# A change to a kernel

A Trainium2 kernel in raw Bass. Each change is traced through the code before it is run; then its result is given, and at the end why.

## The inputs

From the reference program:

~~~python
kernel_name = 'mk_seq_preln_d2_jaxref_r8_6e454f'
~~~

The reference program's inputs, by name, type and shape:

~~~text
L0_attn_x: float32 [8, 512, 128]
L0_attn_Wq: float32 [128, 128]
L0_attn_bq: float32 [128]
L0_attn_Wk: float32 [128, 128]
L0_attn_bk: float32 [128]
L0_attn_Wv: float32 [128, 128]
L0_attn_bv: float32 [128]
L0_attn_Wo: float32 [128, 128]
L0_attn_bo: float32 [128]
L0_attn_W1: float32 [128, 512]
L0_attn_b1: float32 [512]
L0_attn_W2: float32 [512, 128]
L0_attn_b2: float32 [128]
L0_attn_g1: float32 [128]
L0_attn_beta1: float32 [128]
L0_attn_g2: float32 [128]
L0_attn_beta2: float32 [128]
L0_ffn_Wr: float32 [128, 16]
L0_ffn_br: float32 [16]
L0_ffn_W1: float32 [16, 128, 512]
L0_ffn_b1: float32 [16, 512]
L0_ffn_W2: float32 [16, 512, 128]
L0_ffn_b2: float32 [16, 128]
L1_attn_w_qkv: float32 [384, 128]
L1_attn_b_qkv: float32 [384]
L1_attn_w1_write: float32 [64, 128]
L1_attn_w2_write: float32 [64, 128]
L1_attn_w1_read: float32 [64, 128]
L1_attn_w2_read: float32 [64, 128]
L1_attn_w_out: float32 [128, 128]
L1_attn_b_out: float32 [128]
L1_attn_decay_logits: float32 [16]
L1_attn_bias_scale: float32 [16]
L1_ffn_router_w: float32 [8, 128]
L1_ffn_w1: float32 [8, 512, 128]
L1_ffn_b1: float32 [8, 512]
L1_ffn_w2: float32 [8, 128, 512]
L1_ffn_b2: float32 [8, 128]
~~~

## The kernel

This version passes the check below. Parts that the changes do not touch are left out, as marked.

~~~python
from contextlib import ExitStack
import numpy as np
import concourse.bass as bass
from concourse import mybir
F32 = mybir.dt.float32
BF16 = mybir.dt.bfloat16
I32 = mybir.dt.int32
ALU = mybir.AluOpType
ACT = mybir.ActivationFunctionType
AX_X = mybir.AxisListType.X
P = 128
D = 128
B, S = 8, 512
T = S // P
H = 16
HD = D // H
# ... lines 17 to 21 left out
PARTS = 3
PAIRS = PARTS * PARTS
STACK = PAIRS * HD
NG = B * T
TOK = NG * P
CH = 2
# ... lines 28 to 30 left out
def sem(signal):
    return signal[0]
def per_turn(signal):
    return signal[1]
def turn(signal, i, n):
    return signal[0], i * signal[1] + (n + signal[2])
# ... lines 37 to 64 left out
def widen(ap, n):
    k = len(ap.shape)
    return ap.unsqueeze(k).to_broadcast(list(ap.shape) + [n])
def build(nc, ins, out):
    ctx = ExitStack()
    with ctx:
        def sb(name, shape, dt=F32):
            return ctx.enter_context(nc.sbuf_tensor(name, shape, dt))
        def dram(name, shape, dt):
            return nc.dram_tensor(name, shape, dt).ap()
        X = sb("X", [P, B * T, D])
# ... lines 76 to 79 left out
        XN = sb("XN", [P, T, D])
        YN = sb("YN", [P, T, D])
        YT = sb("YT", [P, S])
# ... lines 83 to 86 left out
        common = dict(X=X, ident=ident, half=half, eps=eps, pad=pad, XN=XN, YN=YN, YT=YT, stat=stat, mv=mv, ve=ve, rstd=rstd)
        for tag in ("L0", "L1"):
            common[f"{tag}_loads"] = ctx.enter_context(nc.semaphore(f"{tag}_loads"))
            common[f"{tag}_put"] = [ctx.enter_context(nc.semaphore(f"{tag}_put{u}")) for u in range(1 if tag == "L0" else 2)]
# ... lines 91 to 96 stand in the diff
                W1 = inner.enter_context(nc.sbuf_tensor(f"{tag}_W1", [P, E, F + FC + D], F32))
                W2 = inner.enter_context(nc.sbuf_tensor(f"{tag}_W2", [P, E, FC, D], F32))
# ... lines 99 to 104 stand in the diff
        @block.sync
        def _(sp):
            rows = ins["x"].rearrange("(n p) d -> p n d", p=P)
            for n in range(2):
                sp.dma_start(c["X"][:, n * T:(n + 1) * T, :], rows[:, n * T:(n + 1) * T, :]).then_inc(loaded, 16)
# ... lines 110 to 117 left out
def spread(rows):
    return rows[:, :].unsqueeze(1).to_broadcast([rows.shape[0], H, S])
# ... lines 120 to 131 left out
def norm_root(pool, c, norm, i, j):
    pool.wait_ge(*turn(norm["mean"], i, (j + 1) * T))
    pool.wait_ge(*turn(norm["out"], i, j * T))
    pool.tensor_tensor(c["ve"][:, :], c["mv"][:, :, 1], c["eps"][:, :], ALU.add).then_inc(sem(norm["eps_added"]), 1)
    pool.wait_ge(*turn(norm["eps_added"], i, j + 1))
    pool.tensor_tensor(c["rstd"][:, :], c["ve"][:, :], c["half"][:, :], ALU.pow).then_inc(sem(norm["rstd"]), 1)
# ... lines 138 to 150 left out
        act.activation(dst(t), src(t), ACT.Identity, scale=c["rstd"][:, t:t + 1], bias=c["ns"][:, t:t + 1]
                       ).then_inc(sem(norm["out"]), 1)
# ... lines 153 to 157 left out
def stack_left(sp, stack, parts_d, signal, first):
    _, n, columns = stack.shape
    src = parts_d.rearrange("a (d h) s -> (a d) (h s)", h=H)[:, first * columns:(first + n) * columns]
    sp.dma_start(stack, src.unsqueeze(1).to_broadcast([src.shape[0], PARTS, n * columns])).then_inc(sem(signal), 16)
def stack_right(sp, stack, parts_d, signal, first):
    rows, n, columns = stack.shape
    src = parts_d.rearrange("b (d h) s -> d b (h s)", h=H)[:, :, first * columns:(first + n) * columns]
    for a in range(PARTS):
        at = a * rows // PARTS
        sp.dma_start(stack[at:at + rows // PARTS], src).then_inc(sem(signal), 16)
class Route:
    def __init__(self, nc, ctx, c, tag, E):
        def sb(name, shape, dt=F32):
            return ctx.enter_context(nc.sbuf_tensor(f"{tag}_{name}", shape, dt))
        self.nc, self.tag, self.E, self.first = nc, tag, E, tag == "L0"
        self.x, self.ident, self.eps, self.half = c["X"], c["ident"], c["eps"], c["half"]
        self.put = c[f"{tag}_put"]
        self.NT = CH * NG + E - 1
        self.wr = sb("wr", [P, E])
        self.br = sb("br", [P, E])
        self.stat = sb("rstat", [P, T, 6])
        self.mv = sb("rmv", [P, T, 2])
# ... lines 180 to 186 stand in the diff
        self.dest = sb("dest", [P, NG, CH], I32)
        self.origin = sb("origin", [P, E])
        self.cursor = sb("cursor", [P, E])
        self.column = sb("column", [P, 2])
        self.XT = sb("XT", [P, S]) if self.first else c["YT"]
        self.NB = len(self.put)
        self.XN = sb("XN", [P, self.NB, T, CH, ROW])
# ... lines 194 to 197 left out
        self.eq2 = sb("eq2", [P, CH, T, E])
        self.choice = sb("choice", [P, CH, T, E])
        self.both = sb("both", [P, T, E], BF16)
        self.red = sb("red", [P, 4, T])
        self.place = sb("place", [P, CH, T])
        self.place_i = sb("place_i", [P, self.NB, CH, T], I32)
# ... lines 204 to 218 left out
        self.counted, self.listed, self.listed_t, self.listing, self.spread, self.t_made = self.flags
        self.x_d = nc.dram_tensor(f"{tag}_xd", [E * CAP, ROW], F32).ap()
        self.y_d = nc.dram_tensor(f"{tag}_yd", [CH * TOK + (self.NT + E) * P, D], F32).ap()
# ... lines 222 to 233 left out
        self.turned, self.copied, self.logits = sig("r_turned"), sig("r_copied"), sig("r_logits")
        self.steps, self.exped, self.ranked = sig("r_steps", self.STEPS), sig("r_exped"), sig("r_ranked")
        self.go = sig("r_go")
    def constants(self, pool, made):
        exact = dict(allow_small_or_imprecise_dtypes=True)
        E = self.E
        pool.iota(self.desc[:, :, :], pattern=[[0, T], [-1, E]], base=E, channel_multiplier=0, **exact).then_inc(made, 1)
        pool.iota(self.dest[:, :, :], pattern=[[P, NG], [TOK, CH]], base=0, channel_multiplier=1).then_inc(made, 1)
        pool.iota(self.origin[:, :], pattern=[[CAP, E]], base=0, channel_multiplier=0, **exact).then_inc(made, 1)
        pool.iota(self.cursor[:, :], pattern=[[CAP, E]], base=0, channel_multiplier=0, **exact).then_inc(made, 1)
        pool.iota(self.column[:, 0:1], pattern=[[0, 1]], base=0, channel_multiplier=1, **exact).then_inc(made, 1)
        pool.iota(self.column[:, 1:2], pattern=[[0, 1]], base=0, channel_multiplier=P, **exact).then_inc(made, 1)
        pool.memset(self.ones[:, :], 1.0).then_inc(made, 1)
        pool.memset(self.tri[:, :], 1.0).then_inc(made, 1)
        pool.wait_ge(made, 8)
        pool.affine_select(out=self.tri[:, :], in_=self.tri[:, :], compare_op=ALU.is_gt, fill=0.0,
                           base=0, pattern=[[1, P]], channel_multiplier=-1).then_inc(made, 1)
# ... lines 251 to 263 left out
    def root(self, pool, i):
# ... lines 265 to 287 left out
    def weigh(self, pe, i, bank):
        E = self.E
# ... lines 290 to 298 left out
    def rank(self, pe, i, bank):
        E = self.E
# ... lines 301 to 308 left out
    def choose(self, dve, i, part, bank):
# ... lines 310 to 325 left out
        if part == "a":
            self.n = 0
            raw = bank[:, 0:T * E].rearrange("p (t e) -> p t e", e=E)
# ... lines 329 to 385 left out
    def table(self, dve, list_bank, spread_bank):
# ... lines 387 to 397 left out
        src, s = 0, 1
        while s < E:
            dst = 2 if src == 1 else 1
            step(dve.tensor_tensor(self.tiles[:, dst, E:], self.tiles[:, src, E:], self.tiles[:, src, E - s:E + E - s], ALU.add))
            src, s = dst, 2 * s
# ... lines 403 to 438 left out
def layer0_attention(nc, ins, c, r, expert_w1, expert_w2):
    with ExitStack() as ctx:
        def sb(name, shape, dt=F32):
            return ctx.enter_context(nc.sbuf_tensor(f"a_{name}", shape, dt))
# ... lines 443 to 446 left out
        def flag(name):
            flags.append(r.ctx.enter_context(nc.semaphore(f"a_{name}")))
            return flags[-1]
# ... lines 450 to 455 left out
        X, XN, YN, YT, ident = c["X"], c["XN"], c["YN"], c["YT"], c["ident"]
# ... lines 457 to 466 left out
        part = sb("part", [P, 2, PARTS, S], BF16)
        w1_rows = expert_w1[:, :, :].rearrange("p e f -> p (e f)")
# ... lines 469 to 480 left out
        PT = w2_rows.rearrange("p (j k s) -> p j k s", k=2, s=S)
# ... lines 482 to 499 left out
        PV = ctx.enter_context(nc.psum_tensor("a_PV", [P, S], F32))
# ... lines 501 to 504 left out
        norm, tail_norm = norm_signals(sig, 2), norm_signals(lambda name, per: sig("t" + name, per), 1)
        norm.update(negated=sig("norm_negated", 2), shift=sig("norm_shift", 2))
        tail_norm.update(negated=sig("tnorm_negated"), shift=sig("tnorm_shift"))
        c = dict(c, ns=sb("ns", [P, T]))
        turned, yT = sig("turned"), sig("yT")
# ... lines 510 to 517 left out
        summed, high, rest, mid, low = (sig(name, 2) for name in ("summed", "high", "rest", "mid", "low"))
# ... lines 519 to 528 left out
        r_made, blanked, cleared = flag("r_made"), flag("blanked"), flag("cleared")
# ... lines 530 to 550 left out
        FIRST = [("turned", 1, 0)] + [("projected", 1, n) for n in range(4)] + [("v", 1, 0)]
        SECOND = [use for u in range(UNITS) for use in pieces(u, False, False, True, False)]
        ROOMS = [PC, PV, TB, ST[:, 0, :], ST[:, 1, :]] + [FB[n][:, :] for n in range(BANKS)]
        opening = dict(zip(FIRST + SECOND, [None] * len(ROOMS) + FIRST + SECOND))
        bank_of = {use: ROOMS[k % len(ROOMS)] for k, use in enumerate(FIRST + SECOND)}
# ... lines 556 to 597 left out
        def low_of(eng, i, z):
            eng.wait_ge(*turn(mid, i, z + 1))
            eng.tensor_tensor(part[:, z, 2, :], rot[:, z, 1, :], part[:, z, 1, :], ALU.subtract
                               ).then_inc(sem(low), 1)
# ... lines 602 to 751 left out
        def _(act):
            prime(act, signals[1::3])
            act.wait_ge(firsts, 16 * FIRSTS)
            def evacuate(use, i, PC=PC):
                kind, batch, n = use
# ... lines 757 to 1009 left out
        def _(pe):
# ... lines 1011 to 1013 left out
            def front(prev, use, i):
                if prev[use]:
                    kind, batch, n = prev[use]
                    pe.wait_ge(*turn(readers[kind][0], i + batch, readers[kind][1](n)))
            def piece(use, i, prev, PC=PC):
                kind, batch, n = use
# ... lines 1020 to 1163 left out
            values(B - 1, NQ - 1, 3)
            turn_values(B - 1, NQ - 1)
            for use in LAST:
# ... lines 1167 to 1172 stand in the diff
KR1 = IR + PAIRS * PAST
NEG = -1.0e30
def layer1_attention(nc, ins, c, r, expert_w1, expert_w2):
    with ExitStack() as ctx:
        def sb(name, shape, dt=F32):
            return ctx.enter_context(nc.sbuf_tensor(f"c_{name}", shape, dt))
# ... lines 1179 to 1182 left out
        def flag(name):
            flags.append(r.ctx.enter_context(nc.semaphore(f"c_{name}")))
            return flags[-1]
        NQ = H // QUAD
        HALF = 64
        NEWTON = 3
        UQ = QUAD + 1
        SPOTS = 8
        BUFFERS = 4
        X, XN, ident = c["X"], c["XN"], c["ident"]
# ... lines 1193 to 1201 left out
        dec = sb("dec", [P, 4, H])
        bias = sb("bias", [P, H])
        ramp = sb("ramp", [P, P + 4])
        table_of_decays = sb("table", [P, H, P])
        expo = sb("expo", [P, 4, H])
# ... lines 1207 to 1210 left out
        part = sb("part", [P, BUFFERS, PARTS, S], BF16)
        length = sb("length", [P, 2, T * H])
        guess = sb("guess", [P, 2, T * H])
        power = sb("power", [P, 2, T * H])
        three_halves = sb("three_halves", [P, 2, T * H])
        halved = sb("halved", [P, 2, T * H], I32)
        raw = sb("raw", [P, 2, S])
        rem = sb("rem", [P, 2, S])
        QS = sb("QS", [P, H, QC], BF16)
# ... lines 1220 to 1222 left out
        V = sb("V", [P, T, H * (HD + 1) + 32 - HD - 1])
        values_of = V[:, :, 0:H * (HD + 1)].rearrange("p t (h e) -> p t h e", e=HD + 1)
# ... lines 1225 to 1227 left out
        MD = sb("MD", [P, T, H])
        M = sb("M", [P, T, H])
        parted = sb("parted", [P, T, 2 * QUAD], BF16)
        less = sb("less", [P, 2, S], BF16)
# ... lines 1232 to 1237 stand in the diff
        flat = LP[0][:, :, :].rearrange("p t n -> p (t n)")
        LQ = flat[:, 0:6 * LINES].rearrange("p (t n) -> p t n", n=LINES)
        LK = flat[:, 6 * LINES:(6 + T) * LINES].rearrange("p (t n) -> p t n", n=LINES)
# ... lines 1241 to 1246 left out
        r_d = nc.dram_tensor("c_r", [PARTS, LINES, S], BF16).ap()
        w_d = nc.dram_tensor("c_w", [PARTS, LINES, S], BF16).ap()
        rd_d = nc.dram_tensor("c_rd", [PARTS, LINES, QC], BF16).ap()
        wd_d = nc.dram_tensor("c_wd", [PARTS, LINES, S], BF16).ap()
# ... lines 1251 to 1255 left out
        PV = ctx.enter_context(nc.psum_tensor("c_PV", [P, S], F32))
        TB = ctx.enter_context(nc.psum_tensor("c_TB", [P, S], F32))
        SPANS = [(0, 0, S), (S, 2 * P, S), (S + 2 * P, 3 * P, S)]
        PIECES = [(r_d, 0, S), (w_d, 0, S), (wd_d, 0, S), (rd_d, P, S), (rd_d, P + S, 2 * P)]
        IN = [2, 3, 0, 1, 2]
        weights, made, table_made, made2 = flag("weights"), flag("made"), flag("table_made"), flag("made2")
        norm = norm_signals(sig, 1)
        turned, xT = sig("turned"), sig("xT")
        made_qk, projected = sig("made_qk", 2), sig("projected", 2)
        high, mid, rest, low = sig("high", 2), sig("mid", 2), sig("rest", 2), sig("low", 2)
        valued, vdone, vplaced = sig("valued"), sig("vdone"), sig("vplaced")
        pointed, points = sig("pointed", 8), sig("points", 8)
        product, crossed, squared = sig("product", 4), sig("crossed", 2), sig("squared", 2)
        summed, root, unit = sig("summed", 4), sig("root", 4), sig("unit", 2)
        newton = sig("newton", 4 * NEWTON)
        decayed = sig("decayed", 4)
        lined, lraw = sig("lined", 5), sig("lraw", 5)
        lhigh, lmid, lrest, lthird = sig("lhigh", 5), sig("lmid", 5), sig("lrest", 5), sig("lthird", 5)
        stored = [sig("stored0", 16 * 4), sig("stored1", 16 * 2), sig("stored2", 16 * 2), sig("stored3", 16)]
# ... lines 1275 to 1277 left out
        logit, inc_decayed, diag = sig("logit", 4 * H), sig("inc_decayed", H), sig("diag", H)
        maxed = sig("maxed", 4 * H, 4)
# ... lines 1280 to 1282 left out
        pv, pvcopied, pvturned, inv = sig("pv", NQ), sig("pvcopied", NQ), sig("pvturned", NQ), sig("inv", NQ)
        attn = sig("attn", NQ, 2)
        at_turned, attT, wo, biased, added = sig("at_turned"), sig("attT"), sig("wo"), sig("biased"), sig("added")
# ... lines 1286 to 1291 stand in the diff
        LATE.update({10 + n: [("line", n)] for n in range(5)})
        TAIL = {1: [("at", 0)], 2: [("wo", 0)]}
        ROUTE = {15: [("r_turned", 0)], 18: [("r_logits", 0)]}
        RANK = {6: [("r_ranked", 0)]}
        CHOICES = {(3, 1): 'cd', (3, 2): 'e', (3, 3): 'f'}
# ... lines 1297 to 1303 left out
        readers = {"turned": (xT, lambda n: 1), "qk": (projected, lambda n: n + 1), "v": (vdone, lambda n: 1),
                   "points": (points, lambda n: n + 1), "line": (lraw, lambda n: n + 1), "at": (attT, lambda n: 1),
# ... lines 1306 to 1315 left out
        OPEN = ([("turned", 1, 0)] + [("points", 1, n) for n in range(8)] + [("qk", 1, 0), ("qk", 1, 1), ("v", 1, 0)]
                + [("line", 1, n) for n in range(5)])
        NEXT = [use for p in range(SPOTS * NQ) for use in pieces(p, False, False, True, False)]
        ROOMS = [PV, INC, DIAG, PAST31, PAST2, TB, ST[:, 0, :], ST[:, 1, :]]
        opening = dict(zip(OPEN, [None] * len(ROOMS) + OPEN))
        opening.update(zip(NEXT, [OPEN[-1]] + NEXT))
        bank_of = {use: ROOMS[k % len(ROOMS)] for k, use in enumerate(OPEN)}
# ... lines 1323 to 1325 left out
        def turns(eng, run):
# ... lines 1327 to 1331 left out
            run(B - 1, True, False, False, True, order_of(True, False, False, True, ("pv", -1, NQ - 1)))
        def next_quad(i, g, k=1):
# ... lines 1334 to 1339 stand in the diff
        def _(sp):
            sp.dma_start(WQ[:, :], ins["c_qkv"]).then_inc(weights, 16)
# ... lines 1342 to 1346 left out
            sp.dma_start(dec[:, 0, :], ins["c_decay"].partition_broadcast(P)).then_inc(weights, 16)
# ... lines 1348 to 1352 left out
            sp.dma_start(rd_d[:, :, 0:P].rearrange("a p s -> p a s"), QS[0:LINES, 0:PARTS, 0:P]).then_inc(weights, 16)
            sp.wait_ge(weights, 16 * NW)
            def hold():
                sp.sem_inc(sem(passed), 1)
# ... lines 1357 to 1369 left out
            def store_lines(n):
# ... lines 1371 to 1373 left out
                for k, (dst, at, width) in enumerate(PIECES):
                    sp.wait_ge(*turn(lthird, n, k + 1))
                    store_parts_of(sp, dst, part[:, IN[k]], at, 0, width, stored[IN[k]])
            def lines_stored(n, z):
                for s in ((stored[2], stored[3]) if z == 0 else (stored[0], stored[1], stored[2])):
# ... lines 1379 to 1393 left out
                sp.wait_ge(*turn(scored, i, UQ * (g + 1)))
                hold()
# ... lines 1396 to 1401 stand in the diff
            lines_stored(0, 0)
            stack_points(0, 0)
# ... lines 1404 to 1454 left out
        def _(pool):
# ... lines 1456 to 1478 left out
            def shape_table():
                pool.wait_ge(table_made, 7 + H)
                pool.affine_select(out=table_of_decays[:, :, :], in_=table_of_decays[:, :, :], compare_op=ALU.is_gt,
                                   fill=0.0, base=0, pattern=[[0, H], [-1, P]], channel_multiplier=1).then_inc(made, 1)
            def bias_tokens(i):
                pool.wait_ge(*turn(added, i, 0))
                pool.tensor_tensor(XB[:, :, :], X[:, bass.ds(i * T, T), :], over(bo[:, :], 1, T), ALU.add
                                   ).then_inc(sem(biased), 1)
            def rest_of(i, z):
                pool.wait_ge(*turn(high, i, z + 1))
                pool.wait_ge(*turn(lmid, i, 0))
                pool.wait_ge(*turn(lthird, i, 0))
                pool.tensor_tensor(rem[:, z, :], raw[:, z, :], part[:, z, 0, :], ALU.subtract).then_inc(sem(rest), 1)
            def low_of(i, z):
                pool.wait_ge(*turn(mid, i, z + 1))
                pool.tensor_tensor(part[:, z, 2, :], rem[:, z, :], part[:, z, 1, :], ALU.subtract).then_inc(sem(low), 1)
            def put(i, ns):
# ... lines 1496 to 1560 stand in the diff
            bias_tokens(B - 2)
            put(B - 4, range(CH * T))
            r.table_constants(pool)
            bias_tokens(B - 1)
            r.root(pool, B - 2)
            put(B - 3, range(CH * T))
            put(B - 2, range(4))
            r.root(pool, B - 1)
            put(B - 2, range(4, CH * T))
            put(B - 1, range(CH * T))
        @block.scalar
        def _(act):
            prime(act, signals[1::3])
            def start_table():
                act.wait_ge(weights, 16 * NW)
                act.wait_ge(table_made, 1)
# ... lines 1577 to 1582 stand in the diff
                act.activation(table_of_decays[:, h, :], ramp[:, 0:P], ACT.Exp, scale=dec[:, 3, h:h + 1]).then_inc(table_made, 1)
            def evacuate(use, i, PV=PV):
                kind, batch, n = use
                b = i + batch
                if kind == "turned":
                    act.wait_ge(*turn(turned, b, 1))
                    act.wait_ge(*turn(valued, b, 0))
                    act.activation(XT[:, 1:S + 1], PV[:, :], ACT.Copy).then_inc(sem(xT), 1)
                elif kind == "qk":
                    act.wait_ge(*turn(made_qk, b, n + 1))
                    act.wait_ge(*turn(lrest, b, 0))
                    if n == 0:
                        act.activation(raw[:, 0, :], PV[:, :], ACT.Identity, scale=float(HD) ** -0.5, bias=qcol[:, 0:1]
                                       ).then_inc(sem(projected), 1)
                    else:
                        act.activation(raw[:, 1, :], PV[:, :], ACT.Identity, bias=cols[:, 1:2]).then_inc(sem(projected), 1)
                    act.wait_ge(*turn(projected, b, n + 1))
                    act.wait_ge(*turn(stored[n], b, 0))
                    act.activation(part[:, n, 0, :], raw[:, n, :], ACT.Copy).then_inc(sem(high), 1)
                elif kind == "points":
                    act.wait_ge(*turn(pointed, b, n + 1))
                    act.wait_ge(*turn(lined, b, 0) if n < T else turn(product, b, 0))
                    act.activation(LP[n // T][:, n % T, :], PV[:, 0:4 * LINES], ACT.Copy).then_inc(sem(points), 1)
# ... lines 1606 to 1611 stand in the diff
                    act.wait_ge(*turn(stored[IN[n]], b, (0, 0, 16 * 3, 16, 16)[n]))
                    act.activation(part[0:LINES, IN[n], 0, 0:width], raw[0:LINES, n % 2, 0:width], ACT.Copy
                                   ).then_inc(sem(lhigh), 1)
                elif kind == "r_turned":
                    r.copy_tokens(act, b, PV)
                elif kind == "at":
                    act.wait_ge(*turn(at_turned, b, 1))
                    act.activation(ATT[:, :], PV[:, :], ACT.Copy).then_inc(sem(attT), 1)
            def middle_part(z, b):
                act.wait_ge(*turn(rest, b, z + 1))
                act.activation(part[:, z, 1, :], rem[:, z, :], ACT.Copy).then_inc(sem(mid), 1)
            def line_middle(n, b):
                width = PIECES[n][2]
                act.wait_ge(*turn(lrest, b, n + 1))
                act.activation(part[0:LINES, IN[n], 1, 0:width], rem[0:LINES, n % 2, 0:width], ACT.Copy
                               ).then_inc(sem(lmid), 1)
            def minus_max(i, g):
                act.wait_ge(*turn(mturned, i, g + 1))
                act.wait_ge(*turn(scored, i, UQ * (g - 1)))
                act.activation(less[0:2 * QUAD, g % 2, :], TB[0:2 * QUAD, :], ACT.Copy).then_inc(sem(mset), 1)
            def place_values(i):
                act.wait_ge(*turn(vdone, i, 1))
                act.wait_ge(*turn(pv, i, 0))
                act.activation(values_of[:, :, :, 0:HD], fresh[:, :, :].rearrange("p t (h d) -> p t h d", d=HD), ACT.Copy
# ... lines 1636 to 1652 stand in the diff
                    evacuate(use, -1)
                    if use == ("points", 2, 0):
                        middle_part(0, 1)
                    if use == ("points", 2, 1):
                        middle_part(1, 1)
            minus_max(0, 0)
            def run(i, tail, n1, n2, routed, prev):
# ... lines 1660 to 1669 left out
                for g in range(NQ):
# ... lines 1671 to 1679 left out
                    act.wait_ge(*turn(pv, i, g + 1))
                    act.wait_ge(*turn(pvturned, i, g))
                    act.activation(pvs[:, :], PV[:, :], ACT.Copy).then_inc(sem(pvcopied), 1)
# ... lines 1683 to 1688 stand in the diff
            evacuate(("r_turned", -1, 0), B)
            r.exponentials(act, B - 1)
        @block.vector
        def _(dve):
            norm_measure(dve, c, norm, 0, 0, lambda t: X[:, t, :])
# ... lines 1694 to 1696 left out
            dve.memset(three_halves[:, :, :], 1.5).then_inc(made2, 1)
            dve.wait_ge(made2, 4)
            dve.memset(values_of[:, :, :, HD:HD + 1], 1.0).then_inc(made2, 1)
            dve.wait_ge(made2, 5)
            norm_scale(dve, c, norm, 0, 0, lambda t: XN[:, t, :], lambda t: X[:, t, :])
# ... lines 1702 to 1713 stand in the diff
                r.take_stats(dve, i)
            def route_scale(i):
                r.scale(dve, i, range(T), opening=(i < 2))
            def x_tile(i, t):
                return X[:, bass.ds(i * T + t, 1), :].rearrange("p a d -> p (a d)")
            def measure(i):
                norm_measure(dve, c, norm, i, 0, lambda t: x_tile(i, t))
            def scale(i):
                dve.wait_ge(*turn(turned, i, 0))
                norm_scale(dve, c, norm, i, 0, lambda t: XN[:, t, :], lambda t: x_tile(i, t))
            def sums(i, z):
                dve.wait_ge(*turn(squared, i, z + 1))
                dve.tensor_reduce(length[:, z, :].rearrange("p (t h) -> p t h", t=T),
                                  prod[:, 0, :, :].rearrange("p t (e h) -> p t h e", e=PAST),
                                  AX_X, ALU.add).then_inc(sem(summed), 1)
                dve.wait_ge(*turn(summed, i, 2 * z + 1))
                dve.tensor_scalar(length[:, z, :], length[:, z, :], 1e-24, None, ALU.max).then_inc(sem(summed), 1)
                if z == 0:
                    return
                dve.wait_ge(*turn(summed, i, 4))
                dve.tensor_scalar(halved[:, :, :], length[:, :, :].bitcast(I32), 1, None, ALU.logical_shift_right
                                  ).then_inc(sem(root), 1)
                dve.tensor_scalar(length[:, :, :], length[:, :, :], -0.5, None, ALU.mult).then_inc(sem(root), 1)
                dve.wait_ge(*turn(root, i, 1))
                dve.tensor_scalar(guess[:, :, :].bitcast(I32), halved[:, :, :], -1.0, float(0x5f3759df),
                                  ALU.mult, ALU.add).then_inc(sem(root), 1)
            def decay(i):
                dve.wait_ge(*turn(newton, i, 4 * NEWTON))
                rn = guess[:, :, :].rearrange("p z (t h) -> p z t h", t=T)
                dve.tensor_tensor(rn[:, 0], rn[:, 0], over(bias[:, :], 1, T), ALU.mult).then_inc(sem(root), 1)
                dve.wait_ge(*turn(root, i, 4))
                for z in range(2):
                    v = line[:, z, :, :].rearrange("p t (e h) -> p t e h", e=PAST)
                    dve.tensor_tensor(v, v, over(rn[:, z], 2, PAST), ALU.mult).then_inc(sem(unit), 1)
# ... lines 1748 to 1753 stand in the diff
                                      v[:, kt + 1:T], over(DQ[:, 0:n, :], 2, PAST), ALU.mult).then_inc(sem(decayed), 1)
                    first += n
                dve.tensor_tensor(LK[:, :, :].rearrange("p t (e h) -> p t e h", e=PAST),
                                  line[:, 1, :, :].rearrange("p t (e h) -> p t e h", e=PAST),
                                  over(over(DQ[:, 3, :], 1, PAST), 1, T), ALU.mult).then_inc(sem(decayed), 1)
            def values(i, PV=PV):
                dve.wait_ge(*turn(valued, i, 1))
                dve.wait_ge(*turn(vplaced, i, 0))
                dve.tensor_tensor(fresh[:, :, :], PV[:, :].rearrange("p (t d) -> p t d", d=D), over(bv[:, :], 1, T),
                                  ALU.add).then_inc(sem(vdone), 1)
            def add_tokens(i):
                xb = X[:, bass.ds(i * T, T), :]
                dve.wait_ge(*turn(wo, i, 1))
                dve.wait_ge(*turn(biased, i, 1))
                dve.tensor_tensor(xb, PV[:, :].rearrange("p (t d) -> p t d", d=D),
                                  XB[:, :, :], ALU.add).then_inc(sem(added), 1)
            def maxima(i, h):
# ... lines 1771 to 1784 left out
                dve.tensor_tensor(sd, DIAG[:, :].rearrange("p (t k) -> p t k", k=P),
                                  inc[:, :].rearrange("p (t k) -> p t k", k=P), ALU.add).then_inc(sem(diag), 1)
                dve.wait_ge(*turn(diag, i, h + 1))
                dve.tensor_reduce(MD[:, :, h], sd, AX_X, ALU.max).then_inc(sem(maxed), 1)
            def join(i, g):
# ... lines 1790 to 1794 left out
                dve.tensor_scalar(parted[:, :, 0:QUAD], MD[:, :, hs], -1.0, None, ALU.mult).then_inc(sem(mhigh), 1)
                dve.wait_ge(*turn(mhigh, i, g + 1))
                dve.scalar_tensor_tensor(parted[:, :, QUAD:], MD[:, :, hs], -1.0, parted[:, :, 0:QUAD], ALU.mult,
                                         ALU.subtract).then_inc(sem(mlow), 1)
            def attend(i, g):
                dve.wait_ge(*turn(pvturned, i, g + 1))
                heads = TB[:, :].rearrange("p (t j e) -> p t j e", t=T, e=32)
                dve.reciprocal(rec[:, :, :], heads[:, :, :, HD]).then_inc(sem(inv), 1)
                dve.wait_ge(*turn(inv, i, g + 1))
# ... lines 1804 to 1816 stand in the diff
                maxima(0, h)
            join(0, 0)
            sums(1, 0)
# ... lines 1820 to 1874 left out
        def _(pe):
            prime(pe, signals[2::3])
            def front(prev, use, i):
                if prev[use]:
                    kind, batch, n = prev[use]
                    pe.wait_ge(*turn(readers[kind][0], i + batch, readers[kind][1](n)))
            def piece(use, i, prev, PV=PV):
                kind, batch, n = use
# ... lines 1883 to 1913 left out
                elif kind == "line":
                    src, tiles = [(line[:, 0], range(T)), (line[:, 1], range(T)), (LK, range(T)), (LQ, range(T)),
# ... lines 1916 to 2007 left out
            def values(i, g, kt, prev):
# ... lines 2009 to 2015 left out
                for j in range(QUAD):
                    if kt == 0:
                        src = PT[:, j, 0, :]
                    elif kt == 1:
                        src = PT[:, j, 1, 0:3 * P]
                    elif kt == 2:
                        src = PT[:, QUAD, j // 2, (j % 2) * 2 * P:(j % 2 + 1) * 2 * P]
                    else:
                        src = PT[:, j, 1, 3 * P:4 * P]
# ... lines 2025 to 2079 left out
def expert_tiles(nc, ins, c, r, W1, W2, out):
    tag, E, first, NT = r.tag, r.E, r.first, r.NT
    func = ACT.Relu if first else ACT.Gelu
    with ExitStack() as ctx:
        def sb(name, shape, dt=F32):
            return ctx.enter_context(nc.sbuf_tensor(f"{tag}_{name}", shape, dt))
        flags = []
        def flag(name):
            flags.append(ctx.enter_context(nc.semaphore(f"{tag}_{name}")))
            return flags[-1]
        def after(eng, signal, n):
            if n > 0:
                eng.wait_ge(signal, n)
        GB, WB, YB, MB = 6, 4, len(c[f"{tag}_scattered"]), 4
        assert NT <= P
        X, ident = c["X"], c["ident"]
# ... lines 2096 to 2102 left out
        got = sb("got", [P, MB, CH, T, D])
        x_d, y_d = r.x_d, r.y_d
        PS = [ctx.enter_context(nc.psum_tensor(f"{tag}_P{n}", [P, S], F32)) for n in range(8)]
        loads, scattered = c[f"{tag}_loads"], c[f"{tag}_scattered"]
        gathered = [flag(f"gathered{n}") for n in range(GB)]
        g_turned, g_copied, w1_set = flag("g_turned"), flag("g_copied"), flag("w1_set")
        di_set = flag("di_set")
        hidden, acted, y, y_set = flag("hidden"), flag("acted"), flag("y"), flag("y_set")
# ... lines 2111 to 2116 stand in the diff
        block = ctx.enter_context(nc.Block())
        @block.sync
        def _(sp):
            sp.wait_ge(r.listing, 1)
            for put in r.put:
                sp.wait_ge(put, 16 * CH * T * B // r.NB)
# ... lines 2123 to 2130 left out
            results = y_d[0:CH * TOK].rearrange("(k n p) d -> p k n d", k=CH, p=P)
            rows = out.rearrange("(n p) d -> p n d", p=P)
            def load(i):
                after(sp, mixed2, T * (i - MB + 1))
                for k in range(CH):
                    sp.dma_start(got[:, i % MB, k, :, :], results[:, k, i * T:(i + 1) * T, :]
                                 ).then_inc(y_loaded[i % MB], 16)
# ... lines 2138 to 2149 stand in the diff
        @block.gpsimd
        def _(pool):
            for s in r.stale[0::2]:
                pool.sem_clear(s)
            for n in range(NT):
                pool.wait_ge(di_set, n + 1)
                pool.wait_ge(y_set, n + 1)
                pool.indirect_dma_start(y_d, bass.IndirectOffsetOnAxis(di[:, n % YB:n % YB + 1], 0),
# ... lines 2158 to 2172 left out
        def _(dve):
# ... lines 2174 to 2185 left out
            def set_dest(n):
# ... lines 2187 to 2189 left out
                dve.scalar_tensor_tensor(di[:, n % YB:n % YB + 1], xg[:, n % GB, D:ROW].bitcast(I32), keep[:, n:n + 1],
                                         aside[:, n:n + 1], ALU.mult, ALU.add).then_inc(di_set, 1)
            def set_result(n):
# ... lines 2193 to 2196 left out
                dve.tensor_tensor(ys[:, n % YB, :], PS[6 + n % 2][:, 0:D], W1s[:, n % WB, F + FC:], ALU.add
# ... lines 2198 to 2201 left out
            for n in range(NT):
                set_dest(n)
                if n > 0:
                    set_result(n - 1)
                if n + 3 < NT:
# ... lines 2207 to 2213 stand in the diff
                        dve.wait_ge(mixed1, T * (i + 1))
                    for t in range(T):
# ... lines 2216 to 2222 stand in the diff
            def turn_tokens(n):
                pe.wait_ge(gathered[n % GB], 16 * (n // GB + 1))
# ... lines 2225 to 2257 left out
def rotary():
# ... lines 2259 to 2264 left out
    turned = np.arange(D).reshape(H, HD).T.reshape(-1)
    return np.ascontiguousarray(np.stack([cos * scale, sin * scale, cos, sin])[:, turned].astype(f))
def lay_out(v):
    turned = np.arange(D).reshape(H, HD).T.reshape(-1)
# ... lines 2269 to 2320 left out
~~~

## The check

Each version is built for the chip and then run in the instruction-level simulator with its race detector on. The run must end, and the outputs must be finite and agree with the reference within bounds. A version can fail by a data race, a semaphore race, a deadlock, NaN or inf, wrong values, a read of memory that it has not written, or a refusal by the build. The simulator fills memory that was never written with NaN and refuses most reads of bytes that still belong to an earlier tile.

## Change 1, to the kernel above

~~~diff
--- before.py
+++ after.py
@@ -91,6 +91,7 @@
             common[f"{tag}_scattered"] = [ctx.enter_context(nc.semaphore(f"{tag}_scattered{u}")) for u in range(4)]
         for name in ("loaded", "made"):
             common[name] = ctx.enter_context(nc.semaphore(name))
+        common["L0_gate"] = sb("L0_gate", [P, CH, NG])
         load_inputs(nc, ins, common)
         for tag, E, attention in (("L0", E0, layer0_attention), ("L1", E1, layer1_attention)):
             with ExitStack() as inner:
@@ -99,6 +100,7 @@
                 route = Route(nc, inner, common, tag, E)
                 attention(nc, ins, common, route, W1, W2)
                 expert_tiles(nc, ins, common, route, W1, W2, out)
+                common["L0_yd"] = route.y_d
 def load_inputs(nc, ins, c):
     loaded, made = c["loaded"], c["made"]
     with nc.Block() as block:
@@ -180,7 +182,7 @@
         self.ve = sb("rve", [P, T])
         self.rstd = sb("rrstd", [P, T])
         self.pad = sb("rpad", [P, 1])
-        self.gate = sb("gate", [P, CH, NG])
+        self.gate = c["L0_gate"] if self.first else sb("gate", [P, CH, NG])
         self.desc = sb("desc", [P, T, E])
         self.tri = sb("tri", [P, P], BF16)
         self.ones = sb("ones", [P, P], BF16)
@@ -1167,6 +1169,7 @@
                 piece(use, B, closing, last_bank[use])
             r.table_products(pe, TB, FB2)
 PAST = 6
+LATER = 5
 LINES = H * PAST
 QC = S + S // 2 + P
 IR = STACK
@@ -1232,6 +1235,8 @@
         w1_rows = expert_w1[:, :, :].rearrange("p e f -> p (e f)")
         PT = w1_rows[:, 0:(QUAD + 1) * 2 * S].rearrange("p (j k s) -> p j k s", k=2, s=S)
         blank = w1_rows[:, 0:E1 * ROW].rearrange("p (e c) -> p e c", e=E1)
+        mixing = w1_rows[:, 0:LATER * CH * T * D].rearrange("p (b k n d) -> p b k n d", k=CH, n=T, d=D)
+        results = c["L0_yd"][0:CH * TOK].rearrange("(k n p) d -> p k n d", k=CH, p=P)
         LP = [sb(f"LP{z}", [P, T, 4 * LINES]) for z in range(2)]
         prod = sb("prod", [P, 2, T, LINES])
         line = sb("line", [P, 2, T, LINES])
@@ -1286,6 +1291,8 @@
         NW = 11 + 1
         r.signals(sig)
         r_made, blanked, cleared = flag("r_made"), flag("blanked"), flag("cleared")
+        mix_loaded = [flag(f"mix_loaded{n}") for n in range(LATER)]
+        mixed1, mixed2 = flag("mixed1"), flag("mixed2")
         EARLY = {21: [("turned", 0)], 22: [("qk", 0)], 23: [("qk", 1)]}
         EARLY.update({24 + n: [("points", n)] for n in range(8)})
         LATE = {4: [("v", 0)]}
@@ -1334,6 +1341,39 @@
             return i + (g + k) // NQ, (g + k) % NQ
         def has_quad(g, k, n1):
             return n1 or g + k < NQ
+        def products(eng, i, z):
+            eng.wait_ge(*turn(points, i, 4 * z + 4))
+            if z:
+                eng.wait_ge(*turn(summed, i, 2))
+            ab, cd = ((0, 1), (2, 3)) if z == 0 else ((0, 2), (1, 3))
+            for n, (a, b) in enumerate((ab, cd)):
+                eng.tensor_tensor(prod[:, n, :, :], LP[z][:, :, a * LINES:(a + 1) * LINES],
+                                  LP[z][:, :, b * LINES:(b + 1) * LINES], ALU.mult).then_inc(sem(product), 1)
+            eng.wait_ge(*turn(product, i, 2 * z + 2))
+            eng.wait_ge(*turn(lined, i, 0))
+            eng.tensor_tensor(line[:, z, :, :], prod[:, 0, :, :], prod[:, 1, :, :], ALU.subtract).then_inc(sem(crossed), 1)
+            eng.wait_ge(*turn(crossed, i, z + 1))
+            eng.tensor_tensor(prod[:, 0, :, :], line[:, z, :, :], line[:, z, :, :], ALU.mult).then_inc(sem(squared), 1)
+        def refine(eng, i):
+            eng.wait_ge(*turn(root, i, 3))
+            y, p = guess[:, :, :], power[:, :, :]
+            for n in range(NEWTON):
+                for k, (dst, a, b, op) in enumerate([(p, y, y, ALU.mult), (p, p, length[:, :, :], ALU.mult),
+                                                     (p, p, three_halves[:, :, :], ALU.add), (y, y, p, ALU.mult)]):
+                    eng.tensor_tensor(dst, a, b, op).then_inc(sem(newton), 1)
+                    eng.wait_ge(*turn(newton, i, 4 * n + k + 1))
+        def line_rest(eng, i, n, bank=None):
+            width = PIECES[n][2]
+            eng.wait_ge(*turn(lhigh, i, n + 1))
+            eng.wait_ge(*turn(lthird, i, n - 1) if n >= 2 else turn(low, i, 2))
+            src = raw[0:LINES, n % 2, 0:width] if bank is None else bank[0:LINES, 0:width]
+            eng.tensor_tensor(rem[0:LINES, n % 2, 0:width], src, part[0:LINES, IN[n], 0, 0:width], ALU.subtract
+                              ).then_inc(sem(lrest), 1)
+        def line_low(eng, i, n):
+            width = PIECES[n][2]
+            eng.wait_ge(*turn(lmid, i, n + 1))
+            eng.tensor_tensor(part[0:LINES, IN[n], 2, 0:width], rem[0:LINES, n % 2, 0:width],
+                              part[0:LINES, IN[n], 1, 0:width], ALU.subtract).then_inc(sem(lthird), 1)
         r.stale = [sem(s) for s in signals] + flags
         block = ctx.enter_context(nc.Block())
         @block.sync
@@ -1396,6 +1436,10 @@
             def quad_logits(i, g):
                 sp.wait_ge(*turn(logit, i, 4 * QUAD * (g + 1)))
                 hold()
+            for n in range(LATER):
+                i = B - LATER + n
+                for k in range(CH):
+                    sp.dma_start(mixing[:, n, k, :, :], results[:, k, i * T:(i + 1) * T, :]).then_inc(mix_loaded[n], 16)
             store_qk(0)
             stack_qk(0, 0)
             store_lines(0)
@@ -1496,65 +1540,38 @@
                 if i >= 0:
                     for n in ns:
                         r.put_row(pool, i, n)
-            def prep(i, first=False):
+            def prep(i, first=False, second=False):
                 if not first:
-                    norm_root(pool, c, norm, i, 0)
+                    if not second:
+                        norm_root(pool, c, norm, i, 0)
                     put(i - 4, range(CH * T))
                     rest_of(i, 0)
                     rest_of(i, 1)
                     low_of(i, 0)
                     low_of(i, 1)
-                for z in range(2):
-                    pool.wait_ge(*turn(points, i, 4 * z + 4))
-                    if z:
-                        pool.wait_ge(*turn(summed, i, 2))
-                    ab, cd = ((0, 1), (2, 3)) if z == 0 else ((0, 2), (1, 3))
-                    for n, (a, b) in enumerate((ab, cd)):
-                        pool.tensor_tensor(prod[:, n, :, :], LP[z][:, :, a * LINES:(a + 1) * LINES],
-                                           LP[z][:, :, b * LINES:(b + 1) * LINES], ALU.mult).then_inc(sem(product), 1)
-                    pool.wait_ge(*turn(product, i, 2 * z + 2))
-                    pool.wait_ge(*turn(lined, i, 0))
-                    pool.tensor_tensor(line[:, z, :, :], prod[:, 0, :, :], prod[:, 1, :, :], ALU.subtract
-                                       ).then_inc(sem(crossed), 1)
-                    pool.wait_ge(*turn(crossed, i, z + 1))
-                    pool.tensor_tensor(prod[:, 0, :, :], line[:, z, :, :], line[:, z, :, :], ALU.mult
-                                       ).then_inc(sem(squared), 1)
                 if first:
                     rest_of(i, 0)
                     rest_of(i, 1)
-                pool.wait_ge(*turn(root, i, 3))
-                y, p = guess[:, :, :], power[:, :, :]
-                for n in range(NEWTON):
-                    for k, (dst, a, b, op) in enumerate([(p, y, y, ALU.mult), (p, p, length[:, :, :], ALU.mult),
-                                                         (p, p, three_halves[:, :, :], ALU.add), (y, y, p, ALU.mult)]):
-                        pool.tensor_tensor(dst, a, b, op).then_inc(sem(newton), 1)
-                        pool.wait_ge(*turn(newton, i, 4 * n + k + 1))
+                    low_of(i, 0)
+                    low_of(i, 1)
+                    return
+                products(pool, i, 0)
+                products(pool, i, 1)
+                refine(pool, i)
                 if i >= 2:
                     r.root(pool, i - 2)
-                def line_rest(n):
-                    width = PIECES[n][2]
-                    pool.wait_ge(*turn(lhigh, i, n + 1))
-                    pool.wait_ge(*turn(lthird, i, n - 1) if n >= 2 else turn(low, i, 2))
-                    pool.tensor_tensor(rem[0:LINES, n % 2, 0:width], raw[0:LINES, n % 2, 0:width],
-                                       part[0:LINES, IN[n], 0, 0:width], ALU.subtract).then_inc(sem(lrest), 1)
-                def line_low(n):
-                    width = PIECES[n][2]
-                    pool.wait_ge(*turn(lmid, i, n + 1))
-                    pool.tensor_tensor(part[0:LINES, IN[n], 2, 0:width], rem[0:LINES, n % 2, 0:width],
-                                       part[0:LINES, IN[n], 1, 0:width], ALU.subtract).then_inc(sem(lthird), 1)
-                if first:
-                    low_of(i, 0)
-                    low_of(i, 1)
-                line_rest(0)
+                line_rest(pool, i, 0)
                 for n in range(1, 5):
-                    line_rest(n)
-                    line_low(n - 1)
-                line_low(4)
+                    line_rest(pool, i, n)
+                    line_low(pool, i, n - 1)
+                line_low(pool, i, 4)
             prep(0, first=True)
+            r.constants(pool, r_made)
             shape_table()
+            norm_root(pool, c, norm, 1, 0)
+            pool.wait_ge(mixed2, T * 2)
             r.blank(pool, blank, blanked)
-            r.constants(pool, r_made)
-            prep(1)
+            prep(1, second=True)
             for i in range(2, B):
                 bias_tokens(i - 2)
                 prep(i)
@@ -1577,6 +1594,7 @@
                 act.activation(dec[:, 2, :], dec[:, 1, :], ACT.Exp, scale=-1.0).then_inc(table_made, 1)
                 act.wait_ge(table_made, 2)
                 act.activation(dec[:, 2, :], dec[:, 2, :], ACT.Ln, bias=1.0).then_inc(table_made, 1)
+            def past_decays():
                 act.wait_ge(table_made, 6)
                 act.activation(DQ[:, :, :], expo[:, :, :], ACT.Exp).then_inc(table_made, 1)
             def fill_table(h):
@@ -1606,6 +1624,10 @@
                 elif kind == "line":
                     width = PIECES[n][2]
                     act.wait_ge(*turn(lined, b, n + 1))
+                    if i < 0 and batch == 1:
+                        act.activation(part[0:LINES, IN[n], 0, 0:width], PV[0:LINES, 0:width], ACT.Copy
+                                       ).then_inc(sem(lhigh), 1)
+                        return
                     act.wait_ge(*turn(lrest, b, n - 1) if n >= 2 else turn(rest, b, 2))
                     act.activation(raw[0:LINES, n % 2, 0:width], PV[0:LINES, 0:width], ACT.Copy).then_inc(sem(lraw), 1)
                     act.wait_ge(*turn(lraw, b, n + 1))
@@ -1636,17 +1658,17 @@
                                ).then_inc(sem(vplaced), 1)
             for use in OPEN:
                 evacuate(use, -1, bank_of[use])
-                if use[0] == "turned":
+                if use == ("points", 1, 7):
                     start_table()
-                if use[0] == "points":
-                    fill_table(2 * use[2])
-                    fill_table(2 * use[2] + 1)
                 if use == ("qk", 1, 1):
                     middle_part(0, 0)
                     middle_part(1, 0)
+                    past_decays()
                 if use[0] == "line" and use[2]:
                     line_middle(use[2] - 1, 0)
             line_middle(4, 0)
+            for h in range(H):
+                fill_table(h)
             place_values(0)
             for j in range(QUAD):
                 for use in BESIDE[j]:
@@ -1683,6 +1705,7 @@
                 if n1:
                     place_values(i + 1)
             act.wait_ge(cleared, 16)
+            act.wait_ge(mixed2, T * LATER)
             turns(act, run)
             r.exponentials(act, B - 2)
             evacuate(("at", -1, 0), B)
@@ -1702,12 +1725,6 @@
             dve.wait_ge(weights, 16 * NW)
             dve.wait_ge(made, 7)
             dve.tensor_scalar(dec[:, 1, :], dec[:, 0, :], -44.0, None, ALU.max).then_inc(table_made, 1)
-            dve.wait_ge(table_made, 3)
-            dve.tensor_scalar(dec[:, 3, :], dec[:, 2, :], -1.0, None, ALU.mult).then_inc(table_made, 1)
-            dve.tensor_scalar(ramp[:, 0:P], ramp[:, 0:P], 0.0, None, ALU.max).then_inc(table_made, 1)
-            dve.wait_ge(table_made, 5)
-            dve.tensor_tensor(expo[:, :, :], dec[:, 3, :].unsqueeze(1).to_broadcast([P, 4, H]),
-                              widen(ramp[:, P:P + 4], H), ALU.mult).then_inc(table_made, 1)
             dve.tensor_scalar(qcol[:, :], cols[:, 0:1], float(HD) ** -0.5, None, ALU.mult).then_inc(made2, 1)
             def route_measure(i):
                 dve.wait_ge(*turn(added, i, 1))
@@ -1748,6 +1765,7 @@
                 dve.wait_ge(*turn(unit, i, 2))
                 v = line[:, 0, :, :].rearrange("p t (e h) -> p t e h", e=PAST)
                 first = 0
+                dve.wait_ge(table_made, 7)
                 for kt in range(T - 1):
                     n = T - 1 - kt
                     dve.tensor_tensor(LQ[:, first:first + n, :].rearrange("p t (e h) -> p t e h", e=PAST),
@@ -1804,13 +1822,44 @@
                 dve.wait_ge(*turn(at_turned, i, 0))
                 dve.tensor_tensor(AT[:, :, 32 * g:32 * g + 32].rearrange("p t (j e) -> p t j e", e=HD),
                                   heads[:, :, :, 0:HD], widen(rec[:, :, :], HD), ALU.mult).then_inc(sem(attn), 1)
-            sums(0, 0)
-            sums(0, 1)
+            def decays():
+                dve.wait_ge(table_made, 3)
+                dve.tensor_scalar(dec[:, 3, :], dec[:, 2, :], -1.0, None, ALU.mult).then_inc(table_made, 1)
+                dve.tensor_scalar(ramp[:, 0:P], ramp[:, 0:P], 0.0, None, ALU.max).then_inc(table_made, 1)
+                dve.wait_ge(table_made, 5)
+                dve.tensor_tensor(expo[:, :, :], dec[:, 3, :].unsqueeze(1).to_broadcast([P, 4, H]),
+                                  widen(ramp[:, P:P + 4], H), ALU.mult).then_inc(table_made, 1)
+            def mix(n):
+                i = B - LATER + n
+                dve.wait_ge(mix_loaded[n], 16 * CH)
+                for k, mixed in enumerate((mixed1, mixed2)):
+                    if k:
+                        dve.wait_ge(mixed1, T * (n + 1))
+                    for t in range(T):
+                        m = i * T + t
+                        dve.scalar_tensor_tensor(X[:, m, :], mixing[:, n, k, t, :], c["L0_gate"][:, k, m:m + 1], X[:, m, :],
+                                                 ALU.mult, ALU.add).then_inc(mixed, 1)
+            for z in range(2):
+                products(dve, 0, z)
+                sums(0, z)
+            decays()
+            refine(dve, 0)
+            decay(0)
             values(0, bank_of[("v", 1, 0)])
-            dve.wait_ge(table_made, 7)
-            decay(0)
+            line_rest(dve, 0, 0, bank_of[("line", 1, 0)])
+            for n in range(1, 5):
+                line_rest(dve, 0, n, bank_of[("line", 1, n)])
+                line_low(dve, 0, n - 1)
+            line_low(dve, 0, 4)
+            dve.wait_ge(*turn(lrest, 0, 5))
+            dve.sem_inc(sem(lraw), 5)
             measure(1)
+            for n in range(2):
+                mix(n)
             scale(1)
+            for n in range(2, LATER):
+                mix(n)
+            dve.wait_ge(mixed2, T * LATER)
             dve.wait_ge(made, 12)
             dve.wait_ge(r_made, r.MADE)
             for h in range(QUAD):
@@ -2111,6 +2160,7 @@
         y_loaded = [flag(f"y_loaded{n}") for n in range(MB)]
         mixed1, mixed2, written = flag("mixed1"), flag("mixed2"), flag("written")
         LOADS = 16 * (2 * 4 + 2)
+        HERE = B - LATER if first else B
         def expert_of(eng, n):
             return eng.value_load(slots[0:1, 0, n:n + 1], min_val=0, max_val=E - 1)
         ctx.callback(clear, nc, flags + r.flags)
@@ -2138,12 +2188,12 @@
             def write(i):
                 sp.wait_ge(mixed2, T * (i + 1))
                 sp.dma_start(rows[:, i * T:(i + 1) * T, :], X[:, i * T:(i + 1) * T, :]).then_inc(written, 16)
-            for i in range(MB):
+            for i in range(min(MB, HERE)):
                 load(i)
-            for i in range(B):
+            for i in range(HERE):
                 if not first:
                     write(i)
-                if i + MB < B:
+                if i + MB < HERE:
                     load(i + MB)
             if not first:
                 sp.wait_ge(written, 16 * B)
@@ -2207,7 +2257,7 @@
                     set_weights(n + 3)
                     set_tokens(n + 3)
             set_result(NT - 1)
-            for i in range(B):
+            for i in range(HERE):
                 dve.wait_ge(y_loaded[i % MB], 16 * CH * (i // MB + 1))
                 for k, mixed in enumerate((mixed1, mixed2)):
                     if k:
@@ -2216,7 +2266,7 @@
                         n = i * T + t
                         dve.scalar_tensor_tensor(X[:, n, :], got[:, i % MB, k, t, :], r.gate[:, k, n:n + 1], X[:, n, :],
                                                  ALU.mult, ALU.add).then_inc(mixed, 1)
-            dve.wait_ge(mixed2, B * T)
+            dve.wait_ge(mixed2, HERE * T)
         @block.tensor
         def _(pe):
             pe.wait_ge(loads, LOADS)
~~~

### Trace

1. Hunks in order.
- `L0_gate` [P, CH, NG] moves to the outer scope, 2·32·4 = 256 bytes. `common["L0_yd"]` is set after each layer, and `Route.gate` uses the shared tensor for L0.
- `LATER = 5`. `mixing` is a view of W1 columns 0..5119 (5·2·4·128), and `results` is a view of L0's y_d.
- New flags: `mix_loaded0..4`, `mixed1`, `mixed2`.
- `products`, `refine`, `line_rest` and `line_low` become engine-neutral helpers.
- sp issues ten loads into `mixing`.
- Pool's `prep(0)` stops after `low_of`. `constants` moves up, and `blank` waits for `mixed2` 8.
- ACT: `past_decays` is split off, `fill_table` goes after the lines, the batch-0 `line` branch returns early, and there is a `mixed2` wait before `turns`.
- DVE: `decays`, `products`, `refine` and the line splitting for batch 0, plus `mix` and `sem_inc(lraw, 5)`.
- `expert_tiles`: `HERE` = 3 for L0.

2. Is L0_yd bound in time, and are its bytes written? It is set after L0's `expert_tiles` is built, and L1's `layer1_attention` reads it later. L0 scatters finish before L0's own loads; that wait is in left-out lines. L0 mixes batches 0, 1, 2. `min(4, 3)` gives three loads, `i + 4 < 3` never holds, and y_loaded[0..2] each reach 32 against a wait of 32. `mixed2` ends at 12 = HERE·T. L1 mixes i = 3..7 with the gates of L0, which now outlive the inner scope. Every batch is mixed once.

3. Is the W1 overlap ordered? `PT` is `w1_rows[:, 0:5120]` (QUAD appears to be 4), the same range as `mixing`. ACT waits for `mixed2` 20 only before `turns`, and its write into PT lies in left-out lines. From its use in `run`, PT is filled there. `blank` overlaps the first mixing batches. Pool waits for `mixed2` ≥ 8, which frees columns 0..2047; E1·ROW is not printed, but at 8·129 it is 1032. DVE reaches `mix(0)` and `mix(1)` before `scale(1)`, and pool's `norm_root(1)` needs only `measure(1)`, which comes earlier. No cycle appears there.

4. Do the table_made counts hold? DVE makes 1, ACT 2 and 3 in `start_table` after points 7, DVE 4 and 5, then 6, and ACT 7 in `past_decays` after the two `middle_part` calls. Those need pool's `rest_of`, which needs `high`, already issued by ACT. DVE's `decay(0)` waits for 7, and `fill_table` runs after that with dec[:, 3] written. `decays()` needs `start_table`, which needs points 7, while DVE `products` z=1 needs points 8, the same event. No cycle.

5. Does the bank read by DVE stay intact? Batch-0 lines sit at positions 12..16 of OPEN, so rooms 4, 5, 6, 7, 0: PAST2, TB, ST0, ST1, PV. `line_rest` reads the bank on DVE after `lhigh` n+1, so ACT's read of that bank has completed. PE may reuse a line bank only after `readers["line"]` = lraw n+1. DVE adds 5 to lraw after waiting for lrest 5, so reuse of PV by NEXT[0] follows all five reads. Only one PSUM input is used, which is legal. `minus_max(0,0)` reads TB, with its writer behind PE's chain.

6. Does the DVE/ACT chain on lines move? DVE order is rest0, rest1, low0, rest2, low1, rest3, low2, rest4, low3, low4. ACT order is high0, high1, mid0, high2, mid1, high3, mid2, high4, mid3, mid4. rest0 needs high0 and `low` 2; low0 needs mid0; rest2 needs high2 and lthird 1. high0, mid0 and high2 are produced earlier in ACT's order, lthird 1 by DVE's own low0, and `low` 2 by pool's `low_of`, so it runs to the end.

7. What did the early `return` skip? The old path went on through `act.wait_ge(*turn(lraw, ...))` and then `act.wait_ge(*turn(stored[IN[n]], b, (0, 0, 16 * 3, 16, 16)[n]))` before writing `part[0:LINES, IN[n], 0, ...]`. The new branch waits only for `lined` n+1, writes `part[0:LINES, IN[n], 0, 0:width]`, and returns. Is that stored wait met some other way for batch 0?

8. n = 4, IN = 2. Line 0 also lives in part[:, 2]. sp in `store_lines` waits for `lthird` 1 and issues `store_parts_of(sp, dst, part[:, IN[0]], ...)`, a DMA reading part[:, 2] and adding to stored[2]. ACT reaches high4 after mid2, which waits for lrest 3. DVE's rest2 waited for lthird 1, so low0 is finished, but this is exactly the event that only allows sp to issue the store. High4 then waits for `lined` 5, a PE event whose bank (PV) was freed by points 7, and whose data come from `decay(0)`, done before any rest. Nothing in that chain contains stored[2]. ACT therefore overwrites part[0:96, 2, 0, 0:256] while the line-0 DMA may be reading columns 0..511 of the same rows.

9. n = 2, IN = 0. part[:, 0] holds the three parts of q. `store_qk(0)` issues its DMAs from it, and the old wait asked for 48. ACT's high2 follows mid0, which needs lrest 1, which needs `low` 2: again the computation of the low parts, not their storage. The last part's DMA can only be issued once `low` is counted, and nothing waits for the earlier ones either. n = 3 with IN = 1 has the same shape against k's parts, stored[1] 16. The body of `store_qk` is left out, but the removed constant 48 names these DMAs.

10. Could sp or queue order cover it? The Trainium skill's DMA page says the ordering available is the completion semaphore, with data landed at the full increment; a read still in flight is not covered by a compute semaphore on another engine. `lines_stored` is waited on by sp only, and later in sp's stream, so it holds back the stack loads and not ACT. sp also has ten mixing loads queued ahead, which can only delay the stores. The suspicion stays open and becomes the finding.

11. Remaining places. `products` on DVE for batch 0 and on pool from batch 1 share `product`, `crossed` and `squared`. Pool's batch 1 comes after `mixed2` 8, which is after all DVE batch-0 work, so those counts are ordered. `lraw` for batch 1 is raised by ACT only after PE's later lines, whose PE chain passes lraw 5. `mix_loaded[n]` gets 32 from two DMAs and is waited at 32 in full. The new flags are appended before `r.stale` is built.

12. Weighing: no cycle, bad operand or unwritten read was found. The skipped `stored` waits leave ACT writes to `part` unordered with DMA reads in batch 0, at n = 2, 3 and 4. The n = 4 case is fully visible in printed lines. The detector should report that write against the outstanding store; wrong values would only be a consequence. Forecast: a data race on `part` in the opening of L1 attention.

Verdict before the run: it fails with a data race (chance of passing: 7 in 100).

### Result

The version failed with a data race.

~~~text
RaceCondition: Single-core race (core 0)
WRITE(c_part) without proper synchronization with prior op READ(c_part) that updates c_stored0 to 17, but this WRITE only waited on c_stored0 >= 1 since its last clear or decrement (79 increments before that are not counted). The prior op is SDMA packets on HWDGE queue of SP (qSPDynamicHW) engines 0,1,2,3,4,5,6,7,8,9,10,11,12,13,14,15 (#345 on engine 0).
Prior Instruction I-18350 :  SP DMACopy wait:S[c_low]>=2 out=[dt.bfloat16@c_q_set:[[896, 128], [114688, 3], [1, 512]]] in=[dt.bfloat16@c_part_set:[[6144, 128], [512, 3], [1, 512]]] queue=qSPDynamicHW mode=Copy oob_is_err=True cce_op=AluOpType.bypass single_packet=False ant_dge_precooked=True  update:S[c_stored0]+=16
Current Instruction I-20261 : ACT Activation wait:S[c_lined]>=4 out=[dt.bfloat16@c_part_set:[[6144, 96], [1, 512]]] in=[dt.float32@c_ST_set:[[1024, 96], [1, 512]], 0, 1, 0] func=ActivationFunctionType.Copy  update:S[c_lhigh]++1
~~~

## Trying a fix

Step 9 of the trace found this. `c_lined` >= 4 and the `c_ST` source identify line 2, so `IN[2]` is 0; the prior store raises `c_stored0` to 17, where the prime leaves 1. Steps 7 and 8 cover the same omission at lines 3 and 4.

~~~diff
--- before.py
+++ after.py
@@ -1626,4 +1626,5 @@
                     act.wait_ge(*turn(lined, b, n + 1))
                     if i < 0 and batch == 1:
+                        act.wait_ge(*turn(stored[IN[n]], b, (0, 0, 16 * 3, 16, 16)[n]))
                         act.activation(part[0:LINES, IN[n], 0, 0:width], PV[0:LINES, 0:width], ACT.Copy
                                        ).then_inc(sem(lhigh), 1)
~~~

The restored wait asks for 48, 16 and 16 at lines 2, 3 and 4, the passing version's counts, so each overwrite follows the full stores. The stores need only `low` and `lthird` 1, which precede these writes, so a deadlock is unlikely. The main risk is a second fault hidden behind this race: bank reuse after the bulk `lraw` increment, or the mixing loads over `W1`. Passing is more likely than not. Chance of passing: 73 in 100.

The patched version passed the check.

The run confirms that the added wait removes the reported race and that no other fault fails the check; the patched version was not run on a chip. It cures the fault. It gives up the overlap of lines 2, 3 and 4 with unfinished stores. "Steps 7 and 8 cover the same omission at lines 3 and 4" is inexact: step 9 names line 3. That the prime leaves 1, and that the stores "need only" `low` and `lthird` 1, rest on left-out lines.

## Why change 1 failed

Before the change, every line, batch 0 included, passed the `stored` wait in `evacuate` before ACT wrote `part`. A count such as `low` shows that the parts were computed, not that a DMA has read them. By the Trainium skill's DMA page, only the full completion count shows that a DMA is finished.

On a chip, a late DMA could store line values as q's high part in rows 0 to 95. Not run.

The trace in hindsight. The forecast was right. Step 7 found the skipped wait, and step 9 named the reported pair.

Step 9 is false in "The last part's DMA can only be issued once `low` is counted, and nothing waits for the earlier ones": the reported DMA carries all three parts at once, after `low`.

Step 3 is false in "`norm_root(1)` needs only `measure(1)`": it also waits for `norm["out"]`, met by batch 0's scaling.

Step 11 is false in "after all DVE batch-0 work": `maxima(0, h)` and `join(0, 0)` follow `mix` in DVE's stream. What it needs does hold, since `products(dve, 0, z)` comes before `mix`.

The n = 3 and n = 4 overwrites of steps 8 and 9 were not reported. The added line covers them too, but no run tested them alone.

Step 12 is false in "The n = 4 case is fully visible in printed lines": the body of `store_parts_of`, which issues the line-0 store, is left out. Step 9 is false in "the removed constant 48": the diff keeps that line, and the new branch returns before it.

Step 3 (PT filled in `run`, ROW = 129) and step 11 (PE's chain for `lraw`) rested on left-out lines or a guess. The patched version leaves the code they concern as it is and passes, which shows that no fault arises there in the simulator, not that the guesses are exact.

To carry over. When a new branch returns early, list every wait on the skipped path and check which ones guarded memory that the branch still reads or writes. A count showing that data was computed does not show that the DMA reading it has finished.
